# A change to a kernel

A Trainium2 kernel in raw Bass. Each change is traced through the code before it is run; then its result is given, and at the end why.

## The inputs

The reference program's inputs, by name, type and shape:

~~~text
L0_attn_a_h: float32 [8, 512, 128]
L0_attn_a_Wl: float32 [128, 128]
L0_attn_a_Wr: float32 [128, 128]
L0_attn_a_att_l: float32 [1, 16]
L0_attn_a_att_r: float32 [1, 16]
L0_attn_a_Wf: float32 [128, 128]
L0_attn_a_ln_gamma: float32 [128]
L0_attn_a_ln_beta: float32 [128]
L0_attn_b_Wq: float32 [128, 128]
L0_attn_b_Wk: float32 [128, 128]
L0_attn_b_Wv: float32 [128, 128]
L0_attn_b_Wo: float32 [128, 128]
L0_attn_b_bo: float32 [128]
L0_ffn_router_w: float32 [8, 128]
L0_ffn_w1: float32 [8, 128, 512]
L0_ffn_w2: float32 [8, 512, 128]
~~~

## The kernel

This version passes the check below. Parts that the changes do not touch are left out, as marked.

~~~python
from contextlib import ExitStack, contextmanager
import numpy as np
import concourse.bass as bass
from concourse import mybir
P = 128
D = 128
B, N = 8, 512
TILES = B * N // P
GT = N // P
GROUPS = TILES // GT
HA = 8
HDA = D // HA
HB = 16
HDB = D // HB
E = 8
FF = 512
FC = FF // P
TOPK = 2
SLOTS = B * N * TOPK
SGT = 4
SG = SGT * P
SGROUPS = SLOTS // SG
ST = SLOTS // P
EPS = 1e-5
PARTS = 3
KROWS = PARTS * PARTS * HDB
KR1 = KROWS + 1
QUAD = 4
NQUAD = HB // QUAD
STEPS = GT * NQUAD
VW = HDB + 1
NEG = -1.0e30
F32 = mybir.dt.float32
BF16 = mybir.dt.bfloat16
I32 = mybir.dt.int32
ALU = mybir.AluOpType
ACT = mybir.ActivationFunctionType
AX_X = mybir.AxisListType.X
class Chain:
    def __init__(self, eng, sem):
        self.eng, self.sem, self.base, self.n = eng, sem, 0, 0
    def did(self, ins):
        ins.then_inc(self.sem, 1)
        self.n += 1
    def settle(self):
        self.eng.wait_ge(self.sem, self.base + self.n)
    @contextmanager
    def turn(self, i, per):
        start, self.base = self.n, i * per
        yield
        assert self.n - start == per, (self.n - start, per)
        self.n = start
    def after(self, turns, per):
        self.base, self.n = 0, self.n + turns * per
def tables():
    p, t, k = np.arange(P), np.arange(TILES), np.arange(TOPK)
    f = np.float32
    c = {}
    c["ident"] = np.eye(P, dtype=f)
    c["before"] = (p[:, None] < p[None, :]).astype(f)
    c["iota"] = np.tile(np.arange(P, dtype=f), (P, 1))
    c["entry"] = (TOPK * (P * t[None, None, :] + p[:, None, None]) + k[None, :, None]).astype(f).reshape(P, -1)
    c["order"] = np.tile((E - np.arange(E)).astype(f), (P, 1))
    c["head_of"] = (p[:, None] // HDA == np.arange(HA)[None, :]).astype(f)
    c["causal"] = (p[None, :] <= p[:, None]).astype(np.int32)
    c["causal_t"] = (p[:, None] <= p[None, :]).astype(f)
    inv = (f(1.0) / np.power(f(10000.0), np.arange(0, HDB, 2, dtype=f) / f(HDB))).astype(f)
    ang = np.arange(N, dtype=f)[:, None] * inv[None, :]
    ang = np.concatenate([ang, ang], -1).T.astype(f)
    sign = np.where(np.arange(HDB) < HDB // 2, -1.0, 1.0)[:, None]
    cos, sin = np.cos(ang.astype(np.float64)), np.sin(ang.astype(np.float64)) * sign
    for name, s in (("q", HDB ** -0.5), ("k", 1.0)):
        c["cos" + name] = np.repeat(cos * s, HB, 0).astype(f)
        c["sin" + name] = np.repeat(sin * s, HB, 0).astype(f)
    c["mark"] = np.full((1, HB * P), NEG, dtype=f)
    return c
def hybrid_block(nc, a, out):
    with ExitStack() as ctx:
        def sb(name, shape, dt=F32):
            return ctx.enter_context(nc.sbuf_tensor("sb_" + name, shape, dt))
        def sem(name):
            return ctx.enter_context(nc.semaphore(name))
        def sems(name, n):
            return [sem(f"{name}{k}") for k in range(n)]
        def psum(name, cols):
            return ctx.enter_context(nc.psum_tensor(name, [P, cols], F32))
        ps_s = [psum("ps_s0", 1024), psum("ps_s1", 1024)]
        bank = [ps_s[0][:, 0:512], ps_s[0][:, 512:1024], ps_s[1][:, 0:512], ps_s[1][:, 512:1024]]
# ... lines 89 to 91 left out
        C = {k: sb("c_" + k, [P, w]) for k, w in c_shapes.items()}
        causal = sb("causal", [P, P], I32)
        W = {k: sb(k, [P, D]) for k in ("WrT", "WfT", "WqT", "WqrT", "WkT", "WkrT", "WvT", "WoT")}
# ... lines 95 to 116 left out
        HAB = GROUPS * HA
# ... lines 118 to 149 left out
        xg = sb("xg", [P, 4, SGT, D])
        xs = sb("xs", [P, 2, SG])
        hid = sb("hid", [P, FC, SG])
        ys = sb("ys", [P, 4, SGT, D])
        yb = sb("yb", [P, 2, GT, TOPK * D])
        rot = sb("rot", [P, 2, 2, N])
        qk = sb("qk", [P, 2, N])
        part = sb("part", [P, 2, PARTS, N], BF16)
        vE = sb("vE", [P, TILES + 1, HB * VW])
        qb = h[:].rearrange("p t d -> p (t d)").bitcast(BF16).rearrange("p (j c) -> p j c", j=GT)
        kb = sb("kb", [P, GT + 1, HB * P], BF16)
        nm = sb("nm", [P, 2, QUAD])
        pb = xg[:, 0:2]
        pT = xg[:, 2:4].rearrange("p u k q -> p u (k q)")
        pTc = ys[:, 0:2].rearrange("p u k q -> p u (k q)")
        vp = sb("vp", [P, 2, HB * VW])
        vd = sb("vd", [P, 2, HB * VW])
        rden = sb("rden", [P, 2, HB])
        ob = sb("ob", [P, 2, D])
        oT = sb("oT", [P, 2, P])
        markf = sb("markf", [P, 1])
        def dram(name, shape, dt=F32):
            return nc.dram_tensor(name, shape, dt).ap()
# ... lines 173 to 192 left out
        fills = sem("fills")
# ... lines 194 to 235 left out
        mark_ready = sem("mark_ready")
        qk_in = sems("qk_in", GT)
        s_ready = sem("s_ready")
        nm_ready = sem("nm_ready")
        p_ready = sem("p_ready")
        pT_ready = sem("pT_ready")
        pT_copied = sem("pT_copied")
        pTc_ready = sem("pTc_ready")
        vt_ready = sem("vt_ready")
        pv_done = sem("pv_done")
        o_ready = sem("o_ready")
        oT_ready = sem("oT_ready")
        oT_copied = sem("oT_copied")
        wo_done = sem("wo_done")
        out_done = sem("out_done")
        xnT_read = {0: fr_ready, 1: lg_ready[1], 2: v_ready, 3: lg_ready[3]}
        block = ctx.enter_context(nc.Block())
        NCONST = len(C) + 1 + len(W) + 5
        def tile(t):
            return bass.ds(t, 1)
        def flat(ap):
            return ap.rearrange("p a d -> p (a d)")
        @block.sync
        def _(sp):
# ... lines 260 to 263 left out
            for k in C:
                sp.dma_start(C[k][:], a["c_" + k]).then_inc(const_in, 16)
            sp.dma_start(causal[:], a["c_causal"]).then_inc(const_in, 16)
            for k in W:
                sp.dma_start(W[k][:], a[k]).then_inc(const_in, 16)
            sp.dma_start(rwT[:], a["rwT"]).then_inc(const_in, 16)
            sp.dma_start(attr[:], a["attr"]).then_inc(const_in, 16)
            for dst, k in ((gamma, "gamma"), (beta, "beta"), (bo, "bo")):
                sp.dma_start(dst[:], a[k].broadcast_to([P, D])).then_inc(const_in, 16)
            def ffn(r):
                n = r // 2
                sp.sem_inc(xn_saved[r], 2)
                rows = xn_dram[n].rearrange("(t p) d -> p t d", p=P)
                with sp.Fori(0, GROUPS // 2) as i:
                    for u in range(2):
                        g = i * 2 + u
                        sp.wait_ge(xn_ready[r], g + 1)
                        sp.dma_start(rows[:, bass.ds(g * GT, GT), :], xn[:, u]).then_inc(xn_out[r], 16)
                        sp.wait_ge(xn_out[r], g * 16 + 16)
                        sp.sem_inc(xn_saved[r], 1)
                sp.sem_inc(ys_free[r], 4)
                w1r = a["w1"].rearrange("e d f -> d e f")
                w2r = a["w2"].rearrange("e (c f) d -> f e c d", f=P)
                def load_expert(e, u):
                    sp.dma_start(w1b[:, u], flat(w1r[:, tile(e), :])).then_inc(w_in[r][u], 16)
                    sp.dma_start(w2b[:, u], w2r[:, tile(e)].rearrange("f e c d -> f (e c) d")).then_inc(w_in[r][u], 16)
                for u in range(2):
                    load_expert(u, u)
                with sp.Fori(0, SGROUPS // 4) as i:
                    for k in range(4):
                        sp.wait_ge(y_out[r][k], i * (16 * SGT) + 16 * SGT)
                        sp.sem_inc(ys_free[r], 1)
                        if k % 2 == 1:
                            sp.wait_ge(y_ready[r], i * 4 + k + 1)
                            load_expert((i * 2 + 2 + k // 2) % E, k // 2)
                for u in range(2):
                    sp.wait_ge(w_in[r][u], 32 * (E // 2 + 1))
                yr = y_dram[n].rearrange("(t p k) d -> p t (k d)", p=P, k=TOPK)
                with sp.Fori(0, GROUPS // 2) as i:
                    for u in range(2):
                        g = i * 2 + u
                        sp.wait_ge(x_done[r], g + 1)
                        sp.dma_start(yb[:, u], yr[:, bass.ds(g * GT, GT), :]).then_inc(yb_in[r][u], 16)
# ... lines 307 to 317 left out
            def load_qk(g, j):
                t = g * GT + j
                for c in range(PARTS):
                    rows = slice(c * PARTS * HDB, (c + 1) * PARTS * HDB)
                    qsrc = q_dram[:, tile(t)].rearrange("a t d h n -> a (t d) (h n)")
                    ksrc = k_dram[c:c + 1, tile(t)].rearrange("c t d h n -> c (t d) (h n)")
                    sp.dma_start(qb[rows, j], qsrc).then_inc(qk_in[j], 16)
                    sp.dma_start(kb[rows, j + 1], ksrc.broadcast_to([PARTS, HDB, HB * P])).then_inc(qk_in[j], 16)
# ... lines 326 to 339 left out
        def _(pool):
            ch = Chain(pool, pool_chain)
            def hold(s, value):
                pool.wait_ge(s, value)
                pool.sem_inc(spacer["pool"], 1)
# ... lines 345 to 349 left out
            def make_rstd(r):
                pool.wait_ge(stats_done[r], GROUPS)
                pool.tensor_tensor(rstd[:], vareps[:], neghalf[:], ALU.pow).then_inc(rstd_ready[r], 1)
# ... lines 353 to 367 left out
            def ffn(r):
                n = r // 2
                make_rstd(r)
                if r == 1:
                    pool.memset(vE[:], 1.0).then_inc(fills, 1)
                    pool.memset(qb, 1.0).then_inc(fills, 1)
                    pool.memset(kb[:], 0.0).then_inc(fills, 1)
                pool.wait_ge(index_ready[r], 1)
                def columns(G, k):
                    ch.did(pool.tensor_copy(tcol[:, k], token_i[:, bass.ds(G * SGT, SGT)]))
                    ch.did(pool.tensor_copy(ecol[:, k], entry_i[:, bass.ds(G * SGT, SGT)]))
                def gather(k):
                    for j in range(SGT):
                        pool.indirect_dma_start(xg[:, k, j, :], None, xn_dram[n],
                                                bass.IndirectOffsetOnAxis(ap=tcol[:, k, j:j + 1], axis=0))\
                            .then_inc(g_in[r][k], 16)
                def scatter(k):
                    for j in range(SGT):
                        pool.indirect_dma_start(y_dram[n], bass.IndirectOffsetOnAxis(ap=ecol[:, k, j:j + 1], axis=0),
                                                ys[:, k, j, :], None).then_inc(y_out[r][k], 16)
                def settle_hold():
                    ch.settle()
                    pool.sem_inc(spacer["pool"], 1)
                pool.wait_ge(xn_saved[r], GROUPS + 2)
                for k in range(2):
                    columns(k, k)
                ch.settle()
                for k in range(2):
                    gather(k)
                def turn(i, last):
                    for k in range(4):
                        G = i * 4 + k
                        if not (last and k >= 2):
                            k2 = (k + 2) % 4
                            hold(xgT_ready[r], G + 3)
                            hold(ys_free[r], G + 3)
                            columns(G + 2, k2)
                            settle_hold()
                            gather(k2)
                        hold(ys_ready[r], G + 1)
                        scatter(k)
                turns = SGROUPS // 4
                with pool.Fori(0, turns - 1) as i:
                    with ch.turn(i, 8):
                        turn(i, False)
                ch.after(turns - 1, 8)
                turn(turns - 1, True)
                for k in range(4):
                    pool.wait_ge(y_out[r][k], 16 * SGT * turns)
# ... lines 417 to 419 left out
            with pool.Fori(0, GROUPS) as g:
                for m in range(2):
                    pool.wait_ge(part1, g * 2 + m + 1)
                    pool.tensor_tensor(qk[:, m], qk[:, m], part[:, m, 0], ALU.subtract).then_inc(rest1, 1)
                for m in range(2):
                    pool.wait_ge(part2, g * 2 + m + 1)
                    pool.tensor_tensor(part[:, m, 2], qk[:, m], part[:, m, 1], ALU.subtract).then_inc(part3, 1)
            pool.wait_ge(xn_ready[2], GROUPS)
            pool.tensor_tensor(x[:], x[:], bo[:].unsqueeze(1).broadcast_to([P, TILES, D]), ALU.add)\
                .then_inc(bo_added, 1)
            pool.wait_ge(v_copied, GROUPS)
            with pool.Fori(0, GROUPS) as g:
                for s in range(STEPS):
                    j = s // NQUAD
                    if s % NQUAD == 0:
                        hold(pv_done, (g * STEPS + s) - 2 * NQUAD + NQUAD + STEPS)
                        t = g * GT + j
                        pool.tensor_copy(vp[:, j % 2], vE[:, tile(t), :].rearrange("p t c -> p (t c)")).then_inc(vt_ready, 1)
                        pool.tensor_tensor(vd[:, j % 2], vE[:, tile(t + 1), :].rearrange("p t c -> p (t c)"),
                                           vE[:, tile(t), :].rearrange("p t c -> p (t c)"), ALU.subtract)\
                            .then_inc(vt_ready, 1)
                    pool.wait_ge(pT_copied, g * STEPS + s + 1)
                    pool.tensor_tensor(pTc[:, s % 2].rearrange("p (k q) -> p k q", q=P),
                                       pT[:, s % 2].rearrange("p (k q) -> p k q", q=P),
                                       C["causal_t"][:].unsqueeze(1).broadcast_to([P, QUAD, P]), ALU.mult)\
                        .then_inc(pTc_ready, 1)
            ffn(3)
        @block.scalar
        def _(act):
            ch = Chain(act, act_chain)
            def hold(s, value):
                act.wait_ge(s, value)
                act.sem_inc(spacer["act"], 1)
            def copy_xT(r, g, u):
                act.wait_ge(xnT_read[r], g + 1)
                act.wait_ge(xT_ready[r], g + 3)
                act.activation(xnT[:, u], bank[u], ACT.Copy).then_inc(xnT_ready[r], 1)
            with act.Fori(0, GROUPS // 2) as i:
                for u in range(2):
# ... lines 459 to 462 left out
            act.wait_ge(a_pe, 1)
            act.activation(paT[:], bank[5][:, 0:GT * HAB], ACT.Copy).then_inc(a_act, 1)
            act.wait_ge(a_pe, 2)
            act.activation(GT_sb[:], bank[6][:, 0:HAB], ACT.Copy).then_inc(a_act, 1)
            for b in range(2):
                act.wait_ge(a_pe, 4 + b)
                act.activation(fh[:, b * GT:(b + 1) * GT, :].rearrange("p a d -> p (a d)"), bank[b], ACT.Copy)\
                    .then_inc(a_act, 1)
            def ffn(r):
                with act.Fori(0, GROUPS // 2) as i:
                    for u in range(2):
                        copy_xT(r, i * 2 + u, u)
                act.wait_ge(wd_ready[r], 1)
                act.activation(wts[:, 1], wts[:, 1], ACT.Exp).then_inc(we_ready[r], 1)
                with act.Fori(0, SGROUPS) as G:
                    for c in range(FC):
                        act.wait_ge(h_ready[r], G * FC + (c + 1))
                        act.activation(hid[:, c], bank[1 + c], ACT.Gelu).then_inc(gelu_done[r], 1)
            ffn(1)
            act.dma_start(markf[0:1, :], a["c_mark"][:, 0:1]).then_inc(mark_in, 16)
            act.wait_ge(mark_in, 16)
            act.wait_ge(fills, 3)
            act.activation(pT[0:1, 0, :].bitcast(BF16)[:, 0:P], zeros[0:1, 0:P], ACT.Identity, bias=markf[0:1, :])\
                .then_inc(mark_made, 1)
            act.wait_ge(mark_made, 1)
            for hh in range(HB):
                act.dma_start(kb[KROWS:KR1, 0, hh * P:(hh + 1) * P], pT[0:1, 0, :].bitcast(BF16)[:, 0:P]).then_inc(mark_in, 16)
            act.wait_ge(mark_in, 16 * (HB + 1))
            act.sem_inc(mark_ready, 1)
            with act.Fori(0, GROUPS // 2) as i:
                for u in range(2):
# ... lines 494 to 496 left out
                    act.activation(
                        vE[:, bass.ds(g * GT + 1, GT), :].rearrange("p t (h c) -> p (t h) c", c=VW)[:, :, 0:HDB],
                        bank[6 + u].rearrange("p (th c) -> p th c", c=HDB), ACT.Copy).then_inc(v_copied, 1)
                    for m in range(2):
                        act.wait_ge(parts_free, g + 1)
                        act.wait_ge(qk_ready, g * 2 + m + 1)
                        act.activation(part[:, m, 0], qk[:, m], ACT.Copy).then_inc(part1, 1)
                    for m in range(2):
                        act.wait_ge(rest1, g * 2 + m + 1)
                        act.activation(part[:, m, 1], qk[:, m], ACT.Copy).then_inc(part2, 1)
            with act.Fori(0, GROUPS) as g:
                for s in range(STEPS):
                    par = s % 2
                    act.wait_ge(nm_ready, g * STEPS + s + 1)
                    for k in range(QUAD):
                        ins = act.activation(pb[:, par, k, :], ps_s[par][:, 2 * k * P:(2 * k + 1) * P], ACT.Exp,
                                             bias=nm[:, par, k:k + 1])
                    ins.then_inc(p_ready, 1)
                    if s % NQUAD == 2 and s >= NQUAD:
                        j = s // NQUAD - 1
                        act.wait_ge(oT_ready, g * GT + (j + 1))
                        act.activation(oT[:, j % 2], bank[6 + j % 2][:, 256:384], ACT.Copy).then_inc(oT_copied, 1)
                act.wait_ge(oT_ready, g * GT + GT)
                act.activation(oT[:, (GT - 1) % 2], bank[6 + (GT - 1) % 2][:, 256:384], ACT.Copy).then_inc(oT_copied, 1)
            ffn(3)
        @block.vector
        def _(dve):
            chains = iter(dve_chain)
            def new_chain():
                return Chain(dve, next(chains))
            def hold(s, value):
                dve.wait_ge(s, value)
                dve.sem_inc(spacer["dve"], 1)
            def stats(ch, src, g, done):
                for j in range(GT):
                    ch.did(dve.bn_stats(stat6[:, j, :], flat(src[:, tile(g * GT + j), :])))
                ch.settle()
                dve.sem_inc(spacer["dve"], 1)
                for j in range(GT):
                    ch.did(dve.bn_aggr(mv[:, j, :], stat6[:, j, :]))
                ch.settle()
                dve.sem_inc(spacer["dve"], 1)
                ch.did(dve.tensor_copy(mean[:, bass.ds(g * GT, GT)], mv[:, :, 0]))
                dve.tensor_scalar(vareps[:, bass.ds(g * GT, GT)], mv[:, :, 1], EPS, None, ALU.add).then_inc(done, 1)
            def norm(r, extra):
                dve.wait_ge(rstd_ready[r], 1)
                with dve.Fori(0, GROUPS // 2) as i:
                    for u in range(2):
                        g = i * 2 + u
                        dve.wait_ge(xT_ready[r], g + 1)
                        if r != 2:
                            dve.wait_ge(xn_saved[r], g + 1)
                        for j in range(GT):
                            t = g * GT + j
                            ins = dve.tensor_scalar(xn[:, u, j, :], flat(x[:, tile(t), :]), mean[:, tile(t)],
                                                    rstd[:, tile(t)], ALU.subtract, ALU.mult)
                        ins.then_inc(xn_ready[r], 1)
                        if extra:
                            extra(i, g, u)
            dve.wait_ge(consts_made, 5)
            dve.wait_ge(const_in, 16 * NCONST)
            dve.tensor_copy(before_bf[:], C["before"][:]).then_inc(consts_made, 1)
# ... lines 559 to 567 left out
            def leaky_part(i, g, u):
                dve.wait_ge(sr_done, g + 1)
                dve.wait_ge(fr_ready, g + 3)
                dve.tensor_scalar(leaky[:, u], bank[2 + u], 0.01, None, ALU.mult).then_inc(fr_scaled, 1)
                dve.wait_ge(fr_scaled, g + 1)
                dve.tensor_tensor(leaky[:, u], leaky[:, u], bank[2 + u], ALU.max).then_inc(leaky_ready, 1)
# ... lines 574 to 614 left out
            def all_stats(r):
                ch = new_chain()
                with dve.Fori(0, GROUPS) as g:
                    with ch.turn(g, 9):
                        stats(ch, x, g, stats_done[r])
                ch.after(GROUPS, 9)
                ch.settle()
            def bc(ap, n):
                return ap.unsqueeze(2).broadcast_to([P, TILES, n])
            def order():
                return C["order"][:].unsqueeze(1).broadcast_to([P, TILES, E])
            def ffn(r):
                all_stats(r)
                def keep_logits(i, g, u):
                    dve.wait_ge(lg_ready[r], g + 3)
                    dve.tensor_scalar(lg[:, bass.ds(g * GT, GT), :],
                                      bank[2 + u][:, 0:GT * E].rearrange("p (t e) -> p t e", e=E), 1.0, None, ALU.mult)\
                        .then_inc(lg_read[r], 1)
# ... lines 633 to 696 left out
                def copy_x(G, u):
                    dve.wait_ge(xgT_ready[r], G + 5)
                    dve.tensor_copy(xs[:, u], bank[0]).then_inc(xs_ready[r], 1)
                def copy_y(G, k):
                    dve.wait_ge(ys_free[r], G + 1)
                    dve.wait_ge(y_ready[r], G + 1)
                    dve.tensor_copy(ys[:, k].rearrange("p a d -> p (a d)"), bank[5 + k % 2]).then_inc(ys_ready[r], 1)
                copy_x(0, 0)
                def turn(i, last):
                    for k in range(4):
                        G = i * 4 + k
                        if not (last and k == 3):
                            copy_x(G + 1, (k + 1) % 2)
                        copy_y(G, k)
# ... lines 711 to 733 left out
            def rotate(i, g, u):
                for m, (cos, sin) in enumerate((("cosq", "sinq"), ("cosk", "sink"))):
                    for c, tab in enumerate((cos, sin)):
                        dve.wait_ge(proj_ready, g * 4 + 2 * m + c + 1)
                        dve.tensor_tensor(rot[:, m, c], bank[2 + 2 * m + c], C[tab][:], ALU.mult).then_inc(rot_ready, 1)
                for m in range(2):
                    dve.wait_ge(rot_ready, g * 4 + 2 * m + 6)
                    dve.wait_ge(part3, g * 2 + m + 1)
                    dve.tensor_tensor(qk[:, m], rot[:, m, 0], rot[:, m, 1], ALU.add).then_inc(qk_ready, 1)
            dve.sem_inc(rot_ready, 4)
            norm(2, rotate)
            ch = new_chain()
            def softmax(g, s):
                par = s % 2
                hold(s_ready, g * STEPS + s + 1)
                sc = ps_s[par][:].rearrange("p (k w j) -> p k w j", w=2, j=P)
                ch.did(dve.copy_predicated(sc[:, :, 0, :], causal[:].unsqueeze(1).broadcast_to([P, QUAD, P]), sc[:, :, 1, :]))
                ch.settle()
                dve.tensor_reduce(nm[:, par], sc[:, :, 0, :], AX_X, ALU.max, negate=True).then_inc(nm_ready, 1)
            def copy_pT(g, s):
                dve.wait_ge(pT_ready, g * STEPS + s + 1)
                dve.tensor_copy(pT[:, s % 2], bank[4 + s % 2]).then_inc(pT_copied, 1)
            def normalise(g, j):
                o = bank[6 + j % 2][:, 0:HB * VW].rearrange("p (h c) -> p h c", c=VW)
                dve.wait_ge(pv_done, (g * STEPS + (j + 1) * NQUAD) + STEPS)
                ch.did(dve.reciprocal(rden[:, j % 2].unsqueeze(2), o[:, :, HDB:VW]))
                ch.settle()
                dve.tensor_tensor(ob[:, j % 2].rearrange("p (h c) -> p h c", c=HDB), o[:, :, 0:HDB],
                                  rden[:, j % 2].unsqueeze(2).broadcast_to([P, HB, HDB]), ALU.mult).then_inc(o_ready, 1)
            def add_out(g, j):
                t = g * GT + j
                dve.wait_ge(wo_done, t + 1)
                ch.did(dve.tensor_tensor(flat(x[:, tile(t), :]), flat(x[:, tile(t), :]), bank[6 + j % 2][:, 384:512], ALU.add))
            dve.wait_ge(bo_added, 1)
            with dve.Fori(0, GROUPS) as g:
                with ch.turn(g, STEPS + 2 * GT):
                    for s in range(STEPS):
                        softmax(g, s)
                        if s > 0:
                            copy_pT(g, s - 1)
                        if s >= NQUAD and s % NQUAD == 1:
                            normalise(g, s // NQUAD - 1)
                        if s >= NQUAD and s % NQUAD == 3:
                            add_out(g, s // NQUAD - 1)
                    copy_pT(g, STEPS - 1)
                    normalise(g, GT - 1)
                    add_out(g, GT - 1)
            ch.after(GROUPS, STEPS + 2 * GT)
            ch.settle()
            ffn(3)
        @block.tensor
        def _(pe):
# ... lines 786 to 788 left out
            def transposed(r, g, u):
                pe.wait_ge(xn_ready[r], g + 1)
                for j in range(GT):
                    ins = pe.transpose(bank[u][:, j * P:(j + 1) * P], xn[:, u, j, :], ident[:])
                ins.then_inc(xT_ready[r], 1)
                pe.wait_ge(xnT_ready[r], g + 1)
# ... lines 795 to 798 left out
            with pe.Fori(0, GROUPS // 2) as i:
                for u in range(2):
                    g = i * 2 + u
                    transposed(0, g, u)
                    pe.matmul(bank[2 + u], W["WrT"][:], xnT[:, u], start=True, stop=True).then_inc(fr_ready, 1)
                    pe.wait_ge(attb_ready, g + 1)
                    pe.wait_ge(leaky_ready, g + 1)
                    pe.matmul(bank[4][0:HAB, :], attb[:, u], leaky[:, u], start=False, stop=True,
                              skip_group_check=True).then_inc(sr_done, 1)
            pe.wait_ge(a_dve, 2)
            for j in range(GT):
# ... lines 810 to 818 left out
            pe.wait_ge(a_act, 3)
            pe.matmul(bank[7][:, 0:HAB], W["WrT"][:], GT_sb[:], start=True, stop=True).then_inc(a_pe, 1)
            pe.wait_ge(a_dve, 3)
            for b in range(GROUPS):
# ... lines 823 to 826 left out
            def ffn(r):
                pe.sem_inc(xT_ready[r], 2)
                pe.sem_inc(lg_ready[r], 2)
                pe.sem_inc(lg_read[r], 2)
                with pe.Fori(0, GROUPS // 2) as i:
                    for u in range(2):
                        g = i * 2 + u
                        transposed(r, g, u)
                        pe.wait_ge(lg_read[r], g + 1)
                        for j in range(GT):
                            ins = pe.matmul(bank[2 + u][:, j * E:(j + 1) * E], xnT[:, u, j * P:(j + 1) * P], rwT[:],
                                            start=True, stop=True)
                        ins.then_inc(lg_ready[r], 1)
                pe.wait_ge(took_ready[r], 1)
                pe.matmul(bank[4][:, 0:TILES * E], before_bf[:], took[:], start=True, stop=True)
                pe.matmul(bank[5][:, 0:TILES * E], ones_bf[:], took[:], start=True, stop=True).then_inc(rank_ready[r], 1)
                pe.matmul(bank[6][:, 0:ST], zeros[:, 0:P], zeros[:, 0:ST], start=True, stop=True)
                pe.sem_inc(hot_used[r], 2)
                with pe.Fori(0, TILES // 2) as i:
                    for u in range(2):
                        pe.wait_ge(hot_ready[r], i * 2 + u + 1)
                        for c in range(TOPK):
                            ins = pe.matmul(bank[6][:, 0:ST], hot_lo[:, u, c], hot_hi[:, u, c], start=False, stop=True,
                                            skip_group_check=True)
                        ins.then_inc(hot_used[r], 1)
                def turn_tokens(i, k):
                    pe.wait_ge(g_in[r][k], i * (16 * SGT) + 16 * SGT)
                    for j in range(SGT):
                        ins = pe.transpose(bank[0][:, j * P:(j + 1) * P], xg[:, k, j, :], ident[:])
                    ins.then_inc(xgT_ready[r], 1)
                pe.sem_inc(xgT_ready[r], 4)
                turn_tokens(0, 0)
                def turn(i, last):
                    for k in range(4):
                        G, u = i * 4 + k, k // 2
                        if k % 2 == 0:
                            pe.wait_ge(w_in[r][u], i * 32 + 32)
                        pe.wait_ge(xs_ready[r], G + 1)
                        for c in range(FC):
                            pe.matmul(bank[1 + c], w1b[:, u, c * P:(c + 1) * P], xs[:, k % 2], start=True, stop=True)\
                                .then_inc(h_ready[r], 1)
                        if not (last and k == 3):
                            turn_tokens(i + (k + 1) // 4, (k + 1) % 4)
                        for j in range(SGT):
                            for c in range(FC):
                                if j == 0:
                                    pe.wait_ge(gelu_done[r], G * FC + (c + 1))
                                ins = pe.matmul(bank[5 + k % 2][:, j * D:(j + 1) * D], hid[:, c, j * P:(j + 1) * P],
                                                w2b[:, u, c, :], start=(c == 0), stop=(c == FC - 1))
                        ins.then_inc(y_ready[r], 1)
                with pe.Fori(0, SGROUPS // 4 - 1) as i:
                    turn(i, False)
                turn(SGROUPS // 4 - 1, True)
# ... lines 880 to 882 left out
            with pe.Fori(0, GROUPS // 2) as i:
                for u in range(2):
                    g = i * 2 + u
                    transposed(2, g, u)
                    for m, k in enumerate(("WqT", "WqrT", "WkT", "WkrT")):
                        pe.wait_ge(rot_ready, g * 4 + m + 1)
                        pe.matmul(bank[2 + m], W[k][:], xnT[:, u], start=True, stop=True).then_inc(proj_ready, 1)
                    for j in range(GT):
                        ins = pe.matmul(bank[6 + u][:, j * D:(j + 1) * D], xnT[:, u, j * P:(j + 1) * P], W["WvT"][:],
                                        start=True, stop=True)
                    ins.then_inc(v_ready, 1)
            def scores(g, s):
                j, q = divmod(s, NQUAD)
                if q == 0:
                    pe.wait_ge(qk_in[j], g * (16 * 2 * PARTS) + 16 * 2 * PARTS)
                for k in range(QUAD):
                    hc = slice((q * QUAD + k) * P, (q * QUAD + k + 1) * P)
                    ins = pe.matmul(ps_s[s % 2][:, 2 * k * P:(2 * k + 2) * P].rearrange("p (w j) -> p w j", j=P), qb[0:KR1, j, hc], kb[0:KR1, j:j + 2, hc],
                                    start=True, stop=True)
                ins.then_inc(s_ready, 1)
            def turn_weights(g, s):
                pe.wait_ge(p_ready, g * STEPS + s + 1)
                for k in range(QUAD):
                    ins = pe.transpose(bank[4 + s % 2][:, k * P:(k + 1) * P], pb[:, s % 2, k, :], ident[:])
                ins.then_inc(pT_ready, 1)
            def weigh(g, s):
                j, q = divmod(s, NQUAD)
                if q == 0:
                    pe.wait_ge(vt_ready, (g * GT + j) * 2 + 2)
                pe.wait_ge(pTc_ready, g * STEPS + s + 1)
                for k in range(QUAD):
                    hd = q * QUAD + k
                    o = bank[6 + j % 2][:, hd * VW:(hd + 1) * VW]
                    pe.matmul(o, pT[:, s % 2, k * P:(k + 1) * P], vp[:, j % 2, hd * VW:(hd + 1) * VW], start=True, stop=False)
                    ins = pe.matmul(o, pTc[:, s % 2, k * P:(k + 1) * P], vd[:, j % 2, hd * VW:(hd + 1) * VW],
                                    start=False, stop=True)
                ins.then_inc(pv_done, 1)
            def turn_out(g, j):
                pe.wait_ge(o_ready, g * GT + j + 1)
                pe.transpose(bank[6 + j % 2][:, 256:384], ob[:, j % 2], ident[:]).then_inc(oT_ready, 1)
            def project(g, j):
                pe.wait_ge(oT_copied, g * GT + j + 1)
                pe.matmul(bank[6 + j % 2][:, 384:512], oT[:, j % 2], W["WoT"][:], start=True, stop=True).then_inc(wo_done, 1)
            pe.sem_inc(pv_done, STEPS)
            pe.wait_ge(v_copied, GROUPS)
            pe.wait_ge(rot_ready, 4 * GROUPS + 4)
            scores(0, 0)
            def sequence(g, last):
                for s in range(STEPS):
                    if s < STEPS - 1:
                        scores(g, s + 1)
                    elif not last:
                        scores(g + 1, 0)
                    turn_weights(g, s)
                    if s > 0:
                        weigh(g, s - 1)
                    if s >= NQUAD and s % NQUAD == 1:
                        turn_out(g, s // NQUAD - 1)
                    if s >= NQUAD and s % NQUAD == 2:
                        project(g, s // NQUAD - 1)
                weigh(g, STEPS - 1)
                turn_out(g, GT - 1)
                project(g, GT - 1)
            with pe.Fori(0, GROUPS - 1) as g:
                sequence(g, False)
            sequence(GROUPS - 1, True)
            ffn(3)
def kernel(**inputs):
    import concourse.bacc as bacc
    from concourse.bass_utils import run_bass_kernel_spmd
    nc = bacc.Bacc("TRN2", target_bir_lowering=False, num_devices=1)
    i = {k: np.ascontiguousarray(v) for k, v in inputs.items()}
    rows = np.arange(D).reshape(HB, HDB)
    swap = rows.reshape(HB, 2, HDB // 2)[:, ::-1].reshape(HB, HDB).T.reshape(-1)
    rows = rows.T.reshape(-1)
    arrays = {
        "x": i["L0_attn_a_h"].reshape(B * N, D),
        "WrT": i["L0_attn_a_Wr"].T, "WfT": i["L0_attn_a_Wf"].T,
        "WqT": i["L0_attn_b_Wq"][rows].T, "WqrT": i["L0_attn_b_Wq"][swap].T,
        "WkT": i["L0_attn_b_Wk"][rows].T, "WkrT": i["L0_attn_b_Wk"][swap].T,
        "WvT": i["L0_attn_b_Wv"].T, "WoT": i["L0_attn_b_Wo"].T,
        "rwT": i["L0_ffn_router_w"].T,
        "attr": np.tile(i["L0_attn_a_att_r"].reshape(HDA), HA).reshape(D, 1),
        "gamma": i["L0_attn_a_ln_gamma"].reshape(1, D), "beta": i["L0_attn_a_ln_beta"].reshape(1, D),
        "bo": i["L0_attn_b_bo"].reshape(1, D),
        "w1": i["L0_ffn_w1"], "w2": i["L0_ffn_w2"],
    }
    arrays.update({"c_" + k: v for k, v in tables().items()})
    arrays = {"in_" + k: np.ascontiguousarray(v) for k, v in arrays.items()}
    aps = {k[3:]: nc.dram_tensor(k, v.shape, mybir.dt.from_np(v.dtype), kind="ExternalInput").ap()
           for k, v in arrays.items()}
    out = nc.dram_tensor("out_dram", (B * N, D), F32, kind="ExternalOutput").ap()
    hybrid_block(nc, aps, out)
    r = run_bass_kernel_spmd(nc, [arrays], core_ids=[0])
    return r.results[0]["out_dram"].reshape(B, N, D)
~~~

## The check

Each version is built for the chip and then run in the instruction-level simulator with its race detector on. The run must end, and the outputs must be finite and agree with the reference within bounds. A version can fail by a data race, a semaphore race, a deadlock, NaN or inf, wrong values, a read of memory that it has not written, or a refusal by the build. The simulator fills memory that was never written with NaN and refuses most reads of bytes that still belong to an earlier tile.

## Change 1, to the kernel above

~~~diff
--- before.py
+++ after.py
@@ -29,6 +29,8 @@
 NQUAD = HB // QUAD
 STEPS = GT * NQUAD
 VW = HDB + 1
+VC = 32
+LANES = 4
 NEG = -1.0e30
 F32 = mybir.dt.float32
 BF16 = mybir.dt.bfloat16
@@ -52,6 +54,9 @@
         self.n = start
     def after(self, turns, per):
         self.base, self.n = 0, self.n + turns * per
+def step_at(g, s, lag):
+    q, r = divmod(s - lag, STEPS)
+    return g + q, r, not isinstance(g, int) or 0 <= g + q < GROUPS
 def tables():
     p, t, k = np.arange(P), np.arange(TILES), np.arange(TOPK)
     f = np.float32
@@ -152,18 +157,19 @@
         hid = sb("hid", [P, FC, SG])
         ys = sb("ys", [P, 4, SGT, D])
         yb = sb("yb", [P, 2, GT, TOPK * D])
-        rot = sb("rot", [P, 2, 2, N])
+        rot = hid[:].rearrange("p (m c) n -> p m c n", m=2)
         qk = sb("qk", [P, 2, N])
         part = sb("part", [P, 2, PARTS, N], BF16)
         vE = sb("vE", [P, TILES + 1, HB * VW])
         qb = h[:].rearrange("p t d -> p (t d)").bitcast(BF16).rearrange("p (j c) -> p j c", j=GT)
         kb = sb("kb", [P, GT + 1, HB * P], BF16)
         nm = sb("nm", [P, 2, QUAD])
-        pb = xg[:, 0:2]
-        pT = xg[:, 2:4].rearrange("p u k q -> p u (k q)")
-        pTc = ys[:, 0:2].rearrange("p u k q -> p u (k q)")
-        vp = sb("vp", [P, 2, HB * VW])
-        vd = sb("vd", [P, 2, HB * VW])
+        pb = yb[:].rearrange("p u t c -> p (u t c)").rearrange("p (b k j) -> p b k j", b=LANES, j=P)
+        pT = xg[:].rearrange("p u k q -> p u (k q)")
+        pTc = ys[:].rearrange("p u k q -> p u (k q)")
+        vp = sb("vp", [P, 2, HB, VC])
+        vd = sb("vd", [P, 2, HB, VC])
+        oS = sb("oS", [P, 2, NQUAD * P])
         rden = sb("rden", [P, 2, HB])
         ob = sb("ob", [P, 2, D])
         oT = sb("oT", [P, 2, P])
@@ -236,6 +242,8 @@
         mark_ready = sem("mark_ready")
         qk_in = sems("qk_in", GT)
         s_ready = sem("s_ready")
+        merged = sem("merged")
+        rden_ready = sem("rden_ready")
         nm_ready = sem("nm_ready")
         p_ready = sem("p_ready")
         pT_ready = sem("pT_ready")
@@ -243,7 +251,10 @@
         pTc_ready = sem("pTc_ready")
         vt_ready = sem("vt_ready")
         pv_done = sem("pv_done")
+        oS_ready = sem("oS_ready")
+        oq_ready = sem("oq_ready")
         o_ready = sem("o_ready")
+        x_added = sem("x_added")
         oT_ready = sem("oT_ready")
         oT_copied = sem("oT_copied")
         wo_done = sem("wo_done")
@@ -253,6 +264,16 @@
         NCONST = len(C) + 1 + len(W) + 5
         def tile(t):
             return bass.ds(t, 1)
+        TURN_LAG, WEIGH_LAG = 2, 5
+        TAKE_LAG, TURN_RES_LAG, NORM_LAG, OT_LAG, PROJ_LAG, ADD_LAG = 9, 9, 10, 11, 12, 12
+        def slots(eng, slot):
+            for s in range(STEPS):
+                slot(0, s)
+            with eng.Fori(1, GROUPS) as g:
+                for s in range(STEPS):
+                    slot(g, s)
+            for s in range(ADD_LAG + 1):
+                slot(GROUPS, s)
         def flat(ap):
             return ap.rearrange("p a d -> p (a d)")
         @block.sync
@@ -372,6 +393,8 @@
                     pool.memset(vE[:], 1.0).then_inc(fills, 1)
                     pool.memset(qb, 1.0).then_inc(fills, 1)
                     pool.memset(kb[:], 0.0).then_inc(fills, 1)
+                    pool.memset(vp[:], 0.0).then_inc(fills, 1)
+                    pool.memset(vd[:], 0.0).then_inc(fills, 1)
                 pool.wait_ge(index_ready[r], 1)
                 def columns(G, k):
                     ch.did(pool.tensor_copy(tcol[:, k], token_i[:, bass.ds(G * SGT, SGT)]))
@@ -428,19 +451,21 @@
             pool.tensor_tensor(x[:], x[:], bo[:].unsqueeze(1).broadcast_to([P, TILES, D]), ALU.add)\
                 .then_inc(bo_added, 1)
             pool.wait_ge(v_copied, GROUPS)
+            def heads(v):
+                return v.rearrange("p t (h c) -> p (t h) c", c=VW)
+            def values(g, j):
+                t = g * GT + j
+                hold(pv_done, (t + 1) * NQUAD)
+                pool.tensor_copy(vp[:, j % 2, :, 0:VW], heads(vE[:, tile(t), :])).then_inc(vt_ready, 1)
+                pool.tensor_tensor(vd[:, j % 2, :, 0:VW], heads(vE[:, tile(t + 1), :]), heads(vE[:, tile(t), :]),
+                                   ALU.subtract).then_inc(vt_ready, 1)
             with pool.Fori(0, GROUPS) as g:
                 for s in range(STEPS):
-                    j = s // NQUAD
                     if s % NQUAD == 0:
-                        hold(pv_done, (g * STEPS + s) - 2 * NQUAD + NQUAD + STEPS)
-                        t = g * GT + j
-                        pool.tensor_copy(vp[:, j % 2], vE[:, tile(t), :].rearrange("p t c -> p (t c)")).then_inc(vt_ready, 1)
-                        pool.tensor_tensor(vd[:, j % 2], vE[:, tile(t + 1), :].rearrange("p t c -> p (t c)"),
-                                           vE[:, tile(t), :].rearrange("p t c -> p (t c)"), ALU.subtract)\
-                            .then_inc(vt_ready, 1)
+                        values(g, s // NQUAD)
                     pool.wait_ge(pT_copied, g * STEPS + s + 1)
-                    pool.tensor_tensor(pTc[:, s % 2].rearrange("p (k q) -> p k q", q=P),
-                                       pT[:, s % 2].rearrange("p (k q) -> p k q", q=P),
+                    pool.tensor_tensor(pTc[:, s % LANES].rearrange("p (k q) -> p k q", q=P),
+                                       pT[:, s % LANES].rearrange("p (k q) -> p k q", q=P),
                                        C["causal_t"][:].unsqueeze(1).broadcast_to([P, QUAD, P]), ALU.mult)\
                         .then_inc(pTc_ready, 1)
             ffn(3)
@@ -481,7 +506,7 @@
             ffn(1)
             act.dma_start(markf[0:1, :], a["c_mark"][:, 0:1]).then_inc(mark_in, 16)
             act.wait_ge(mark_in, 16)
-            act.wait_ge(fills, 3)
+            act.wait_ge(fills, 5)
             act.activation(pT[0:1, 0, :].bitcast(BF16)[:, 0:P], zeros[0:1, 0:P], ACT.Identity, bias=markf[0:1, :])\
                 .then_inc(mark_made, 1)
             act.wait_ge(mark_made, 1)
@@ -504,20 +529,24 @@
                     for m in range(2):
                         act.wait_ge(rest1, g * 2 + m + 1)
                         act.activation(part[:, m, 1], qk[:, m], ACT.Copy).then_inc(part2, 1)
-            with act.Fori(0, GROUPS) as g:
-                for s in range(STEPS):
-                    par = s % 2
-                    act.wait_ge(nm_ready, g * STEPS + s + 1)
+            def slot(g, s):
+                g0, s0, there = step_at(g, s, 0)
+                if there:
+                    act.wait_ge(nm_ready, g0 * STEPS + s0 + 1)
                     for k in range(QUAD):
-                        ins = act.activation(pb[:, par, k, :], ps_s[par][:, 2 * k * P:(2 * k + 1) * P], ACT.Exp,
-                                             bias=nm[:, par, k:k + 1])
+                        ins = act.activation(pb[:, s0 % LANES, k, :], ps_s[s0 % 2][:, 2 * k * P:(2 * k + 1) * P], ACT.Exp,
+                                             bias=nm[:, s0 % 2, k:k + 1])
                     ins.then_inc(p_ready, 1)
-                    if s % NQUAD == 2 and s >= NQUAD:
-                        j = s // NQUAD - 1
-                        act.wait_ge(oT_ready, g * GT + (j + 1))
-                        act.activation(oT[:, j % 2], bank[6 + j % 2][:, 256:384], ACT.Copy).then_inc(oT_copied, 1)
-                act.wait_ge(oT_ready, g * GT + GT)
-                act.activation(oT[:, (GT - 1) % 2], bank[6 + (GT - 1) % 2][:, 256:384], ACT.Copy).then_inc(oT_copied, 1)
+                g0, s0, there = step_at(g, s, TURN_LAG)
+                if there:
+                    act.wait_ge(pT_ready, g0 * STEPS + s0 + 1)
+                    act.activation(pT[:, s0 % LANES], bank[4 + s0 % 2], ACT.Copy).then_inc(pT_copied, 1)
+                g0, s0, there = step_at(g, s, OT_LAG)
+                if there and s0 % NQUAD == 0:
+                    j = s0 // NQUAD
+                    act.wait_ge(oT_ready, g0 * GT + j + 1)
+                    act.activation(oT[:, j % 2], bank[6 + j % 2][:, 0:P], ACT.Copy).then_inc(oT_copied, 1)
+            slots(act, slot)
             ffn(3)
         @block.vector
         def _(dve):
@@ -742,44 +771,40 @@
                     dve.tensor_tensor(qk[:, m], rot[:, m, 0], rot[:, m, 1], ALU.add).then_inc(qk_ready, 1)
             dve.sem_inc(rot_ready, 4)
             norm(2, rotate)
-            ch = new_chain()
             def softmax(g, s):
                 par = s % 2
                 hold(s_ready, g * STEPS + s + 1)
                 sc = ps_s[par][:].rearrange("p (k w j) -> p k w j", w=2, j=P)
-                ch.did(dve.copy_predicated(sc[:, :, 0, :], causal[:].unsqueeze(1).broadcast_to([P, QUAD, P]), sc[:, :, 1, :]))
-                ch.settle()
+                dve.copy_predicated(sc[:, :, 0, :], causal[:].unsqueeze(1).broadcast_to([P, QUAD, P]), sc[:, :, 1, :])\
+                    .then_inc(merged, 1)
+                dve.wait_ge(merged, g * STEPS + s + 1)
                 dve.tensor_reduce(nm[:, par], sc[:, :, 0, :], AX_X, ALU.max, negate=True).then_inc(nm_ready, 1)
-            def copy_pT(g, s):
-                dve.wait_ge(pT_ready, g * STEPS + s + 1)
-                dve.tensor_copy(pT[:, s % 2], bank[4 + s % 2]).then_inc(pT_copied, 1)
+            def take_out(g, j):
+                dve.wait_ge(pv_done, (g * GT + j + 3) * NQUAD)
+                dve.tensor_copy(oS[:, j % 2], bank[6 + j % 2]).then_inc(oS_ready, 1)
             def normalise(g, j):
-                o = bank[6 + j % 2][:, 0:HB * VW].rearrange("p (h c) -> p h c", c=VW)
-                dve.wait_ge(pv_done, (g * STEPS + (j + 1) * NQUAD) + STEPS)
-                ch.did(dve.reciprocal(rden[:, j % 2].unsqueeze(2), o[:, :, HDB:VW]))
-                ch.settle()
+                o = bank[6 + j % 2].rearrange("p (h c) -> p h c", c=VC)
+                dve.wait_ge(oq_ready, g * GT + j + 1)
+                dve.reciprocal(rden[:, j % 2].unsqueeze(2), o[:, :, HDB:VW]).then_inc(rden_ready, 1)
+                dve.wait_ge(rden_ready, g * GT + j + 1)
                 dve.tensor_tensor(ob[:, j % 2].rearrange("p (h c) -> p h c", c=HDB), o[:, :, 0:HDB],
                                   rden[:, j % 2].unsqueeze(2).broadcast_to([P, HB, HDB]), ALU.mult).then_inc(o_ready, 1)
             def add_out(g, j):
                 t = g * GT + j
                 dve.wait_ge(wo_done, t + 1)
-                ch.did(dve.tensor_tensor(flat(x[:, tile(t), :]), flat(x[:, tile(t), :]), bank[6 + j % 2][:, 384:512], ALU.add))
+                dve.tensor_tensor(flat(x[:, tile(t), :]), flat(x[:, tile(t), :]), bank[6 + j % 2][:, P:2 * P], ALU.add)\
+                    .then_inc(x_added, 1)
+            def slot(g, s):
+                g0, s0, there = step_at(g, s, 0)
+                if there:
+                    softmax(g0, s0)
+                for lag, do in ((TAKE_LAG, take_out), (NORM_LAG, normalise), (ADD_LAG, add_out)):
+                    g0, s0, there = step_at(g, s, lag)
+                    if there and s0 % NQUAD == 0:
+                        do(g0, s0 // NQUAD)
             dve.wait_ge(bo_added, 1)
-            with dve.Fori(0, GROUPS) as g:
-                with ch.turn(g, STEPS + 2 * GT):
-                    for s in range(STEPS):
-                        softmax(g, s)
-                        if s > 0:
-                            copy_pT(g, s - 1)
-                        if s >= NQUAD and s % NQUAD == 1:
-                            normalise(g, s // NQUAD - 1)
-                        if s >= NQUAD and s % NQUAD == 3:
-                            add_out(g, s // NQUAD - 1)
-                    copy_pT(g, STEPS - 1)
-                    normalise(g, GT - 1)
-                    add_out(g, GT - 1)
-            ch.after(GROUPS, STEPS + 2 * GT)
-            ch.settle()
+            slots(dve, slot)
+            dve.wait_ge(x_added, TILES + 2)
             ffn(3)
         @block.tensor
         def _(pe):
@@ -895,57 +920,55 @@
                 j, q = divmod(s, NQUAD)
                 if q == 0:
                     pe.wait_ge(qk_in[j], g * (16 * 2 * PARTS) + 16 * 2 * PARTS)
+                if not isinstance(g, int) or g * STEPS + s >= 2:
+                    pe.wait_ge(p_ready, g * STEPS + (s - 1))
                 for k in range(QUAD):
                     hc = slice((q * QUAD + k) * P, (q * QUAD + k + 1) * P)
-                    ins = pe.matmul(ps_s[s % 2][:, 2 * k * P:(2 * k + 2) * P].rearrange("p (w j) -> p w j", j=P), qb[0:KR1, j, hc], kb[0:KR1, j:j + 2, hc],
-                                    start=True, stop=True)
+                    ins = pe.matmul(ps_s[s % 2][:, 2 * k * P:(2 * k + 2) * P].rearrange("p (w j) -> p w j", j=P),
+                                    qb[0:KR1, j, hc], kb[0:KR1, j:j + 2, hc], start=True, stop=True)
                 ins.then_inc(s_ready, 1)
             def turn_weights(g, s):
                 pe.wait_ge(p_ready, g * STEPS + s + 1)
                 for k in range(QUAD):
-                    ins = pe.transpose(bank[4 + s % 2][:, k * P:(k + 1) * P], pb[:, s % 2, k, :], ident[:])
+                    ins = pe.transpose(bank[4 + s % 2][:, k * P:(k + 1) * P], pb[:, s % LANES, k, :], ident[:])
                 ins.then_inc(pT_ready, 1)
             def weigh(g, s):
                 j, q = divmod(s, NQUAD)
                 if q == 0:
                     pe.wait_ge(vt_ready, (g * GT + j) * 2 + 2)
+                    pe.wait_ge(x_added, g * GT + j + 1)
                 pe.wait_ge(pTc_ready, g * STEPS + s + 1)
-                for k in range(QUAD):
-                    hd = q * QUAD + k
-                    o = bank[6 + j % 2][:, hd * VW:(hd + 1) * VW]
-                    pe.matmul(o, pT[:, s % 2, k * P:(k + 1) * P], vp[:, j % 2, hd * VW:(hd + 1) * VW], start=True, stop=False)
-                    ins = pe.matmul(o, pTc[:, s % 2, k * P:(k + 1) * P], vd[:, j % 2, hd * VW:(hd + 1) * VW],
-                                    start=False, stop=True)
+                for share, v in ((pT, vp), (pTc, vd)):
+                    for k in range(QUAD):
+                        ins = pe.matmul(bank[6 + j % 2][k * VC:(k + 1) * VC, q * P:(q + 1) * P],
+                                        v[:, j % 2, q * QUAD + k, :], share[:, s % LANES, k * P:(k + 1) * P],
+                                        start=share is pT, stop=share is pTc, tile_position=(0, k * VC))
                 ins.then_inc(pv_done, 1)
+            def turn_results(g, j):
+                pe.wait_ge(oS_ready, g * GT + j + 1)
+                for q in range(NQUAD):
+                    ins = pe.transpose(bank[6 + j % 2][:, q * P:(q + 1) * P], oS[:, j % 2, q * P:(q + 1) * P], ident[:])
+                ins.then_inc(oq_ready, 1)
             def turn_out(g, j):
                 pe.wait_ge(o_ready, g * GT + j + 1)
-                pe.transpose(bank[6 + j % 2][:, 256:384], ob[:, j % 2], ident[:]).then_inc(oT_ready, 1)
+                pe.transpose(bank[6 + j % 2][:, 0:P], ob[:, j % 2], ident[:]).then_inc(oT_ready, 1)
             def project(g, j):
                 pe.wait_ge(oT_copied, g * GT + j + 1)
-                pe.matmul(bank[6 + j % 2][:, 384:512], oT[:, j % 2], W["WoT"][:], start=True, stop=True).then_inc(wo_done, 1)
-            pe.sem_inc(pv_done, STEPS)
+                pe.matmul(bank[6 + j % 2][:, P:2 * P], oT[:, j % 2], W["WoT"][:], start=True, stop=True).then_inc(wo_done, 1)
+            pe.sem_inc(pv_done, 2 * NQUAD)
+            pe.sem_inc(x_added, 2)
             pe.wait_ge(v_copied, GROUPS)
             pe.wait_ge(rot_ready, 4 * GROUPS + 4)
-            scores(0, 0)
-            def sequence(g, last):
-                for s in range(STEPS):
-                    if s < STEPS - 1:
-                        scores(g, s + 1)
-                    elif not last:
-                        scores(g + 1, 0)
-                    turn_weights(g, s)
-                    if s > 0:
-                        weigh(g, s - 1)
-                    if s >= NQUAD and s % NQUAD == 1:
-                        turn_out(g, s // NQUAD - 1)
-                    if s >= NQUAD and s % NQUAD == 2:
-                        project(g, s // NQUAD - 1)
-                weigh(g, STEPS - 1)
-                turn_out(g, GT - 1)
-                project(g, GT - 1)
-            with pe.Fori(0, GROUPS - 1) as g:
-                sequence(g, False)
-            sequence(GROUPS - 1, True)
+            def slot(g, s):
+                for lag, do in ((0, scores), (TURN_LAG, turn_weights), (WEIGH_LAG, weigh)):
+                    g0, s0, there = step_at(g, s, lag)
+                    if there:
+                        do(g0, s0)
+                for lag, do in ((TURN_RES_LAG, turn_results), (OT_LAG, turn_out), (PROJ_LAG, project)):
+                    g0, s0, there = step_at(g, s, lag)
+                    if there and s0 % NQUAD == 0:
+                        do(g0, s0 // NQUAD)
+            slots(pe, slot)
             ffn(3)
 def kernel(**inputs):
     import concourse.bacc as bacc
~~~

### Trace

1. The diff in order.
- Constants `VC = 32` and `LANES = 4`; new helper `step_at`.
- `rot` becomes a view of `hid`; `pb` moves onto `yb`; `pT` covers all of `xg`, `pTc` all of `ys`; `vp`/`vd` widen to [P,2,16,32]; `oS` is new.
- New semaphores `merged`, `rden_ready`, `oS_ready`, `oq_ready`, `x_added`.
- Lags and the `slots` driver: g=0 unrolled, `Fori(1, GROUPS)`, then 13 drain slots at g=8.
- Pool: memsets of `vp`/`vd` (`fills` reaches 5), `values`, four lanes for `pTc`.
- ACT: `wait_ge(fills, 5)`; `slot` runs exp, then the copy of `pT` (formerly DVE), then the copy of `oT`.
- DVE: softmax with `merged`, `take_out`, `normalise`, `add_out` with `x_added`; `copy_pT` and the chain removed.
- PE: `scores` gains a `p_ready` wait; `weigh` writes column tiles; `turn_results` is new; `turn_out` and `project` use columns 0:128 and 128:256; `slot` replaces `sequence`.

2. Space, in bytes per partition. `rot` frees 2·2·512·4 = 8192. `vp` and `vd` grow from 1152 to 4096 each, +5888 together; `oS` adds 4096. The net is +1792, a small growth.

3. Views. `yb` holds 2·4·256 = 2048 words and `pb` needs 4·4·128 = 2048. `xg` and `ys` give four lanes of 512 words each. The shapes agree.

4. Does `rot` meet live `hid` data? PE reads `hid` in `ffn(1)`; DVE writes `rot` after `proj_ready`, from matmuls issued later on PE. The Trainium skill's TensorE page says matmuls complete in program order. Before `ffn(3)`, DVE finishes `rot` before `qk_ready`, which ACT waits on before it reaches its GELU writes. Closed.

5. Does the mark write into `pT[0:1, 0]`, now `xg` slot 0, hit a gather or transpose of `ffn(1)`? ACT has waited for the last `h_ready[1]`, issued after every `turn_tokens`. Closed. `ys` is free for Pool because it waited on every `y_out`. `yb` is consumed in a partly omitted part of `ffn`, so only its later use can be judged: the round-3 load follows `y_ready[3]` on SP, after all of attention on PE.

6. Who writes `vp` columns 9..31? The memsets do. `values` writes only `0:VW`, and Pool first passes `v_copied`, which ACT raises after `fills` 5. The memset is therefore complete before the copy. Closed.

7. `step_at` by hand. At g=0, s=1, lag 2: divmod(-1,16) = (-1,15), and g+q = -1 is skipped. At symbolic g=1 the same gives group 0, step 15. At g=8, s=4, lag 5: group 7, step 15. The final add at lag 12 has s0=12 at s=8. Every step appears once.

8. Score banks. For global step n, `pe.wait_ge(p_ready, g * STEPS + (s - 1))` asks for n-1, so exp(n-2) is done, and through `nm_ready` so are DVE's merge and reduction. n=0,1 skip it, and their banks are fresh after the `rot_ready` and `xnT_ready` waits. Closed for n=2 (value 1), n=16 (15) and n=127 (126).

9. Output banks. `pv_done` starts at 8. `values(t)` waits (t+1)·4 = 8+(t-1)·4: weigh of tile t-2 finished. `take_out(t)` waits (t+3)·4 = 8+(t+1)·4: tile t finished. `weigh` at q=0 waits `x_added` ≥ t+1 = 2+(t-1): add of t-2 done. Tile 0 asks for 1 and has 2; tile 31 asks for 32, which is the add of tile 29. Sound.

10. Column tiles. Outputs start at partitions 0/32/64/96 with `tile_position=(0, k * VC)`, matching. Each quadrant's start clears only its own quadrant's bits in the bank, and its previous q block is already complete. Transposing a q block gives columns k·32+c, so head q·4+k sits at the place `normalise` reads. The values hold.

11. Can the pipeline deadlock? `weigh` of tile t is in PE slot 4t+5 and needs the add in DVE slot 4t+4, fed by `project(t-2)` in PE slot 4t+4. DVE slot 4t+9 needs scores issued first in PE slot 4t+9. Pool's `values(t)` needs weigh step 4t-5, in PE slot 4t, before step 4t is weighed at slot 4t+5. ACT's copies need the PE transposes of the same slot, and PE's scores there need exp two steps back. No cycle.

12. Lane reuse. The `pT` copy n waits for `pT_ready` n+1, from PE slot n+2, behind weigh(n-4) in slot n+1. `pb` lane n%4 was read by turn(n-4) in PE slot n-2, before scores(n). Pool's `pTc` write follows `pT_copied` n+1. Four lanes suffice.

13. Banks 4 and 5: who orders the rewrite after the copy out? `turn_weights(n)` writes `bank[4 + n % 2]` and waits only `p_ready` ≥ n+1. The reader is ACT's `act.activation(pT[:, s0 % LANES], bank[4 + s0 % 2], ACT.Copy)` for n-2. Before the change DVE made that copy ahead of softmax(n), so `nm_ready` then `p_ready` implied it. Now ACT slot n issues exp(n) with `p_ready` first and copy(n-2) second.

14. Numbers for n=2. ACT slot 2: exp(2) raises `p_ready` to 3, then copy(0) waits `pT_ready` 1 and reads bank 4. PE slot 4: scores(4) waits `p_ready` 3, then `turn_weights(2)` waits `p_ready` 3 and writes bank 4. Neither implies copy(0).

15. Could another wait cover it? The first weigh is in slot 5, and weigh runs after the turn within a slot. At a middle n=50, PE slot 52 has passed weigh(46) only, which implies copy(46), while copy(48) is needed. The oT waits concern far older tiles, and scores(n+2) again implies only exp(n). PE has no wait on `pT_copied` anywhere. The pair is unordered for ordinary steps, from n=2 on.

16. Time does not close it. After `p_ready` n+1, PE has four score matmuls while ACT starts a 512-column copy. The PSUM page of the Trainium skill says a TensorE write and a ScalarE read of one bank and quadrant at once is a collision.

17. Weighing. Capacity likely holds; counts, tile positions and progress hold. The unordered PE write of bank 4/5 against ACT's read of step n-2 is present on every schedule as a missing edge, and first arises at step 2. Wrong values could only follow from it. The expected result is a data race in PSUM.

Verdict before the run: it fails with a data race (chance of passing: 4 in 100).

### Result

The version failed with a data race.

~~~text
PsumBankConflict: PSUM bank conflict (core 0): PE WRITE(bank4) and the earlier Activation READ(bank4) both use PSUM bank 4, partitions 0-31, and nothing orders them: the earlier instruction is Activation instruction #165 and engine PE is only synchronized with Activation instructions through #164.
Prior Instruction I-1632 : ACT Activation wait:S[pT_ready]>=1 out=[dt.float32@sb_xg_set:[[2048, 128], [1, 512]]] in=[dt.float32@bank4_set:[[512, 128], [1, 512]], 0, 1, 0] func=ActivationFunctionType.Copy  update:S[pT_copied]++1
Current Instruction I-4893 :  PE Matmult wait:S[p_ready]>=3 out=[dt.float32@bank4_set:[[512, 128], [1, 128]]] in=[dt.float32@sb_c_ident_set:[[128, 128], [1, 128]], dt.float32@sb_yb_set+1024:[[2048, 128], [1, 128]]] start_tensor_calc=True stop_tensor_calc=True is_transpose=True tile_size=(128, 128) tile_position=(0, 0) 
~~~

## Why change 1 failed

Another version passed the same check. Against the failing version:

~~~diff
--- before.py
+++ after.py
@@ -928,6 +928,8 @@
                                     qb[0:KR1, j, hc], kb[0:KR1, j:j + 2, hc], start=True, stop=True)
                 ins.then_inc(s_ready, 1)
             def turn_weights(g, s):
+                if not isinstance(g, int) or g * STEPS + s >= 2:
+                    pe.wait_ge(pT_copied, g * STEPS + (s - 1))
                 pe.wait_ge(p_ready, g * STEPS + s + 1)
                 for k in range(QUAD):
                     ins = pe.transpose(bank[4 + s % 2][:, k * P:(k + 1) * P], pb[:, s % LANES, k, :], ident[:])
~~~

The message names ACT's copy of step 0 out of bank 4 and PE's first transpose of step 2 into it. In ACT slot 2, the exp of step 2 raises `p_ready` to 3. Only then does `act.activation(pT[:, s0 % LANES], bank[4 + s0 % 2], ACT.Copy)` run for step 0, on `pT_ready` ≥ 1. In PE slot 4, `turn_weights` waits `p_ready` ≥ 3 and writes the same bank, because both steps are even. The `pb` operand at offset 1024 is lane 2. PE therefore knows ACT through #164, while the copy is #165.

In the passing kernel, DVE copied step n-2 before `softmax(n)`, so `nm_ready` and then `p_ready` carried that order. Moving the copy to ACT behind the exp removed it.

The repair's `pe.wait_ge(pT_copied, g * STEPS + (s - 1))` asks for n-1 copies, so copy n-2 is complete. At n=2 the value is 1. Steps 0 and 1 have no earlier copy in this pipeline. The order is real, so this cures the fault.

The deciding rule is on the Trainium skill's PSUM page and agrees with the message: a TensorE write and a ScalarE read of one bank and quadrant at once raise `PSUM_COLLISION` and can corrupt data. A chip is exposed; the overlap is likely, not run.

The trace in hindsight. Steps 13 and 14 decided it, and their pair, bank 4 and `p_ready` ≥ 3 match the message.

One sentence of step 15 is false. Step 15 says "The oT waits concern far older tiles". For n = 4t+11, `project(t)` in PE slot n+1 waits for the `oT` copy of ACT slot n, issued behind copy n-2 on a strict FIFO engine. So n = 11, 15 and so on are ordered before `turn_weights(n)` in slot n+2. The gap at n=2 and its example n=50 stand.

The other numbers of steps 7 to 15 recount correctly. The result settles the missing edge. The passing version differs only by the added wait, which supports the lane, count and progress checks in steps 7 to 12. Step 5's `yb` remark leaned on omitted lines.

To carry over. When a PSUM read-out moves to another engine, recheck how the bank's next writer learned of the old read; a semaphore raised earlier on the new engine says nothing about a copy issued behind it.
